# Last batch's closing pass: gated partial result computed ahead of the final output-projection pair, with earlier result loads and a PSUM-direct last product

A Trainium2 kernel in raw Bass, reviewed for correctness before it was run.

## The reference

~~~python
import numpy as np
import jax
import jax.numpy as jnp
def _softmax(x, axis=-1):
    return jax.nn.softmax(x, axis=axis)
def _gelu(x):
    return jax.nn.gelu(x, approximate=True)
def _silu(x):
    return jax.nn.silu(x)
def _sigmoid(x):
    return jax.nn.sigmoid(x)
def _layernorm(x, axis=-1, eps=1e-05):
    m = jnp.mean(x, axis=axis, keepdims=True)
    v = jnp.var(x, axis=axis, keepdims=True)
    return (x - m) / jnp.sqrt(v + eps)
def _scatter_add(tgt, idx, src, axis=0):
    return tgt.at[idx].add(src)
def _segment_sum(src, seg, n):
    return jax.ops.segment_sum(src, seg, n)
kernel_name = 'mk_recurrent_d1_jaxref_r4_df7796'
def setup_inputs(seed: int=0):
    np.random.seed(seed)
    _w = jnp.asarray
    def _L0_attn_setup():
        import jax, jax.numpy as jnp
        import numpy as np
        import math
        B, S, DM = (1, 512, 1024)
        H, HKV, HD = (32, 8, 128)
        EPS = 1e-06
        NEG_INF = -1e+30
        def _alibi_slopes(n_heads: int) -> np.ndarray:
            start = 2 ** (-2 ** (-(math.log2(n_heads) - 3)))
            return np.array([start * start ** i for i in range(n_heads)], dtype=np.float32)
        def _rmsnorm(t, w):
            tf = t.astype(jnp.float32)
            inv = jax.lax.rsqrt(jnp.mean(tf * tf, axis=-1, keepdims=True) + EPS)
            return (tf * inv * w).astype(t.dtype)
        key = jax.random.key(seed)
        ks = jax.random.split(key, 5)
        std = 0.02
        return {'x': jax.random.normal(ks[0], (B, S, DM), dtype=jnp.float32), 'Wq': jax.random.normal(ks[1], (H * HD, DM), dtype=jnp.float32) * std, 'Wk': jax.random.normal(ks[2], (HKV * HD, DM), dtype=jnp.float32) * std, 'Wv': jax.random.normal(ks[3], (HKV * HD, DM), dtype=jnp.float32) * std, 'Wo': jax.random.normal(ks[4], (H * HD, DM), dtype=jnp.float32).T * (std / math.sqrt(2 * 32)), 'q_norm_w': jnp.ones((HD,), dtype=jnp.float32), 'k_norm_w': jnp.ones((HD,), dtype=jnp.float32)}
    _L0_attn_in = _L0_attn_setup()
    def _L0_ffn_setup():
        import jax, jax.numpy as jnp
        import numpy as np
        B_, S, D_IN, D_OUT = (4, 512, 1024, 1024)
        N, RANK, ALPHA = (8, 16, 32)
        SCALE = ALPHA / RANK
        key = jax.random.key(seed)
        kx, ka, kb, kw, kbias = jax.random.split(key, 5)
        x = jax.random.normal(kx, (B_, S, D_IN), dtype=jnp.float32)
        lora_A = jax.random.normal(ka, (N, RANK, D_IN), dtype=jnp.float32) * (1.0 / np.sqrt(D_IN))
        lora_B = jax.random.normal(kb, (N, D_OUT, RANK), dtype=jnp.float32) * (1.0 / np.sqrt(RANK))
        W = jax.random.normal(kw, (D_OUT, D_IN), dtype=jnp.float32) * (1.0 / np.sqrt(D_IN))
        bias = jax.random.normal(kbias, (D_OUT,), dtype=jnp.float32) * 0.01
        lora_weights = jnp.full((N,), 1.0 / N, dtype=jnp.float32)
        return {'x': x, 'lora_A': lora_A, 'lora_B': lora_B, 'W': W, 'bias': bias, 'lora_weights': lora_weights}
    _L0_ffn_in = _L0_ffn_setup()
    _d = {'L0_attn_x': _L0_attn_in['x'], 'L0_attn_Wq': _L0_attn_in['Wq'], 'L0_attn_Wk': _L0_attn_in['Wk'], 'L0_attn_Wv': _L0_attn_in['Wv'], 'L0_attn_Wo': _L0_attn_in['Wo'], 'L0_attn_q_norm_w': _L0_attn_in['q_norm_w'], 'L0_attn_k_norm_w': _L0_attn_in['k_norm_w'], 'L0_ffn_lora_A': _L0_ffn_in['lora_A'], 'L0_ffn_lora_B': _L0_ffn_in['lora_B'], 'L0_ffn_W': _L0_ffn_in['W'], 'L0_ffn_bias': _L0_ffn_in['bias'], 'L0_ffn_lora_weights': _L0_ffn_in['lora_weights']}
    _x0 = _d['L0_attn_x']
    _d['L0_attn_x'] = jax.random.normal(jax.random.fold_in(jax.random.key(seed), 1), (4, 512, 1024), dtype=_x0.dtype)
    del _x0
    return _d
def reference(L0_attn_x, L0_attn_Wq, L0_attn_Wk, L0_attn_Wv, L0_attn_Wo, L0_attn_q_norm_w, L0_attn_k_norm_w, L0_ffn_lora_A, L0_ffn_lora_B, L0_ffn_W, L0_ffn_bias, L0_ffn_lora_weights):
    def _L0_attn_ref(x, Wq, Wk, Wv, Wo, q_norm_w, k_norm_w):
        import jax, jax.numpy as jnp
        import numpy as np
        import math
        B, S, DM = (1, 512, 1024)
        H, HKV, HD = (32, 8, 128)
        EPS = 1e-06
        NEG_INF = -1e+30
        def _alibi_slopes(n_heads: int) -> np.ndarray:
            start = 2 ** (-2 ** (-(math.log2(n_heads) - 3)))
            return np.array([start * start ** i for i in range(n_heads)], dtype=np.float32)
        def _rmsnorm(t, w):
            tf = t.astype(jnp.float32)
            inv = jax.lax.rsqrt(jnp.mean(tf * tf, axis=-1, keepdims=True) + EPS)
            return (tf * inv * w).astype(t.dtype)
        b, s, _ = x.shape
        G = H // HKV
        q = (x @ Wq.T).reshape(b, s, H, HD).transpose(0, 2, 1, 3)
        k = (x @ Wk.T).reshape(b, s, HKV, HD).transpose(0, 2, 1, 3)
        v = (x @ Wv.T).reshape(b, s, HKV, HD).transpose(0, 2, 1, 3)
        q = _rmsnorm(q, q_norm_w)
        k = _rmsnorm(k, k_norm_w)
        qg = q.reshape(b, HKV, G, s, HD)
        scores = jnp.einsum('bkgqd,bksd->bkgqs', qg, k) / math.sqrt(HD)
        slopes = jnp.asarray(_alibi_slopes(H)).reshape(HKV, G)
        pos = jnp.arange(s, dtype=jnp.float32)
        rel = pos[None, :] - pos[:, None]
        bias = jnp.where(rel > 0, NEG_INF, slopes[:, :, None, None] * rel)
        attn = jax.nn.softmax(scores + bias[None], axis=-1)
        out = jnp.einsum('bkgqs,bksd->bkgqd', attn, v)
        out = out.reshape(b, H, s, HD).transpose(0, 2, 1, 3).reshape(b, s, H * HD)
        return out @ Wo.T
    def _L0_ffn_ref(x, lora_A, lora_B, W, bias, lora_weights):
        import jax, jax.numpy as jnp
        import numpy as np
        B_, S, D_IN, D_OUT = (4, 512, 1024, 1024)
        N, RANK, ALPHA = (8, 16, 32)
        SCALE = ALPHA / RANK
        h = jnp.einsum('bsd,nrd->nbsr', x, lora_A)
        coef = (SCALE * lora_weights)[:, None, None]
        lora_out = jnp.einsum('nbsr,nor->bso', h, lora_B * coef)
        base = jnp.einsum('bsd,od->bso', x, W) + bias
        return base + lora_out
    x = L0_attn_x
    xn = _layernorm(x, axis=-1)
    s = _L0_attn_ref(xn, L0_attn_Wq, L0_attn_Wk, L0_attn_Wv, L0_attn_Wo, L0_attn_q_norm_w, L0_attn_k_norm_w)
    g = _silu(_L0_ffn_ref(xn, L0_ffn_lora_A, L0_ffn_lora_B, L0_ffn_W, L0_ffn_bias, L0_ffn_lora_weights))
    x = x + s * g
    return x
_drawn_inputs = setup_inputs
def setup_inputs(seed=0):
    import zlib
    import numpy as np
    out = dict(_drawn_inputs(seed))
    spreads = {'L0_attn_q_norm_w': (1.0, 0.6),
     'L0_attn_k_norm_w': (1.0, 0.6),
     'L0_ffn_lora_weights': (0.125, 0.6)}
    factors = {'L0_ffn_bias': 186.427}
    for name, (base, spread) in spreads.items():
        noise = np.random.default_rng([zlib.crc32(name.encode()), seed]).standard_normal(out[name].shape)
        drawn = base * np.exp(spread * noise) if base else spread * noise
        out[name] = jnp.asarray(drawn.astype(out[name].dtype))
    for name, factor in factors.items():
        out[name] = (out[name] * factor).astype(out[name].dtype)
    return out
~~~

## The kernel before

This version passed the check below.

Parts that the change does not touch are left out, as marked.

~~~python
from contextlib import ExitStack
import concourse.bass as bass
from concourse import mybir
ALU = mybir.AluOpType
ACT = mybir.ActivationFunctionType
F32 = mybir.dt.float32
F32R = mybir.dt.float32r
P = 128
BATCH, S, D = 4, 512, 1024
H, HKV, HD = 32, 8, 128
G = H // HKV
NT = S // P
NK = D // P
TILE = 1024
PW = P * NT * (NT + 1) // 2
RMS_EPS, LN_EPS = 1e-6, 1e-5
LORA_SCALE = 2.0
MASKED = -1e38
NG = BATCH * HKV
NH = NG * G
NV = NH
HALF = 448
COL = {"q0": 0, "q1": 128, "k": 256, "gate": 384, "q2": 512, "q3": 640, "v": 768}
NP = 7
HW = 2 * NP
P1, P2, P6, P7, P4, P5, P3 = range(NP)
UNIT = [(P1, P2), (P6, P7), (P4,), (P5, P3)]
FRESH = (P1, P6, P4, P5)
CHAINED = {P2: P1, P7: P6, P3: P5}
FILLS = [P1, P2, P7, P4, P6, P5, P3]
FILL_AT = {P1: (0, 0), P2: (0, 512), P7: (2, 0), P4: (2, 512), P6: (2, 0), P5: (0, 0), P3: (0, 512)}
FILL_SUM = {P7: 1, P6: 2, P5: 3, P3: 4}
KEPT = [P1, P2, P3, P5, P7, P4, P6]
DIRECT = 2 * P3
ON_DVE = 2 * P7
P_AT = [P * i * (i + 1) // 2 for i in range(NT)]
PT_AT = [sum(S - P * m for m in range(k)) for k in range(NT)]
# ... lines 38 to 68 left out
TURNS = turn_order()
TR = {key: i for i, key in enumerate(TURNS)}
LO = {key: i for i, key in enumerate(k for k in TURNS if k[0] != "z")}
PROJS = proj_order()
PJ = {key: i for i, key in enumerate(PROJS)}
# ... lines 74 to 79 left out
def build_layer(nc, x_tok, x_first, xT, wa, wo, wT, lora_a, lora_bt, lw, ffn_b, qw, kw, rel, slopes,
                ident, outT):
    with ExitStack() as ctx:
        def sb(name, shape, dt=F32):
            return ctx.enter_context(nc.sbuf_tensor(name, shape, dt))
        def ps(name):
            return ctx.enter_context(nc.psum_tensor(name, [P, 512], F32))
        def sem(name):
            return ctx.enter_context(nc.semaphore(name))
        weff = nc.dram_tensor("weff", [NK, P, TILE], F32).ap()
        wo_in = nc.dram_tensor("wo_in", [HKV * 4, P, TILE], F32).ap()
        wu = nc.dram_tensor("wu", [HKV * HW, P, 2 * HALF], F32).ap()
        gate_dram = nc.dram_tensor("gate_dram", [2 * NK, P, S], F32).ap()
        xtok = sb("xtok", [P, NT, D])
        xh, xl = sb("xh", [P, NP, 4, 256], F32R), sb("xl", [P, NP, 4, 256], F32R)
        acc = sb("acc", [P, NK, S])
        wh, wl = sb("wh", [P, 4, 2, HALF], F32R), sb("wl", [P, 4, 2, HALF], F32R)
        wb_hi, wb_lo = sb("wb_hi", [P, 2, TILE], F32R), sb("wb_lo", [P, 2, TILE], F32R)
# ... lines 98 to 117 left out
        mv = sb("mv", [P, NT, 2])
        proj_ps = [ps("proj0"), ps("proj1")]
        sc_ps = [ps("sc0"), ps("sc1")]
        tr_ps = [ps("tr0"), ps("tr1"), ps("tr2")]
# ... lines 122 to 127 left out
        x0_in = [sem(f"x0_in{t}") for t in range(NT)]
        wt_in = [sem(f"wt_in{k}") for k in range(NK)]
        weff_out = [sem("weff_out0"), sem("weff_out1")]
        prep_in, prep_bst = [sem("prep_in0"), sem("prep_in1")], [sem("prep_bst0"), sem("prep_bst1")]
        prep_tst = [sem("prep_tst0"), sem("prep_tst1")]
        w_in = [sem(f"w_in{i}") for i in range(4)]
        b_in = [sem("b_in0"), sem("b_in1")]
        gate_out = sem("gate_out")
        fin_in = [sem(f"fin_in{i}") for i in range(4)]
        res_out = [sem(f"res_out{i}") for i in range(4)]
        u_done, w_half = sem("u_done"), sem("w_half")
        out_done, s_done, tr_done, pv_done, weff_done = (
            sem(n) for n in ("out_done", "s_done", "tr_done", "pv_done", "weff_done"))
        u_act, w_hi_done, wb_hi_done = sem("u_act"), sem("w_hi_done"), sem("wb_hi_done")
        exp_done, tr_hi, ot_hi, v_hi_done = (sem(n) for n in ("exp_done", "tr_hi", "ot_hi", "v_hi_done"))
        gate_cols = sem("gate_cols")
        sq_done, ln_done, r0_done = sem("sq_done"), sem("ln_done"), sem("r0_done")
        z_free, gate_exp, lora_hi = sem("z_free"), sem("gate_exp"), sem("lora_hi")
        ln_log, ln_r0 = sem("ln_log"), sem("ln_r0")
        w_ready, wb_ready, bias_ready, v_ready = (
            sem(n) for n in ("w_ready", "wb_ready", "bias_ready", "v_ready"))
        sum_ready, slope_ready, lora_ready, fin_done = (
            sem(n) for n in ("sum_ready", "slope_ready", "lora_ready", "fin_done"))
        u_dve, scored, rs_ready, prob_ready, tr_free, ot_free, out_free = (
            sem(n) for n in ("u_dve", "scored", "rs_ready", "prob_ready", "tr_free", "ot_free", "out_free"))
        w_first = sem("w_first")
        newton, k_ready, q_ready = sem("newton"), sem("k_ready"), sem("q_ready")
        gate_step, gate_ready = sem("gate_step"), sem("gate_ready")
        qkw_step, qkw_ready, lora_scaled, weff_ready = (
            sem(n) for n in ("qkw_step", "qkw_ready", "lora_scaled", "weff_ready"))
        ln_stat, ln_newton, ln_ready, ln_var = (
            sem(n) for n in ("ln_stat", "ln_newton", "ln_ready", "ln_var"))
        fin_step = sem("fin_step")
        prep_t = [sem("prep_t0"), sem("prep_t1")]
        passed = sem("passed")
        CONSTS = 3
        def flat(t, f32=False):
            ap = t[:]
            if len(ap.shape) == 3:
                ap = ap.rearrange("p a n -> p (a n)")
            elif len(ap.shape) == 4:
                ap = ap.rearrange("p a b n -> p (a b n)")
            return ap.bitcast(F32) if f32 else ap
        def prep_place(g, h):
            if (g, h) == (0, 1):
                return misc[:]
            return flat(acc if (g, h) in ((0, 0), (1, 0)) else xtok)
        def prep_tile(g, h, a, c):
            at = 2 * a + c
            return prep_place(g, h)[:, at * 896:at * 896 + 896].rearrange("p (k n) -> p k n", k=2)
        def wt_slot(half, k):
            if half == 1:
                return flat(xtok)[:, 512 * k:512 * k + 512]
            return flat(raw)[:, 512 * k:512 * k + 512] if k < 7 else flat(acc)[:, 3584:4096]
        lora_a_raw, lora_b_raw = misc[:, 0:TILE], misc[:, TILE:2 * TILE]
        lora_a_hi, lora_a_lo = flat(qT_hi), flat(qT_lo)
        lora_b_hi, lora_b_lo = wb_hi[:, 1, :], wb_lo[:, 1, :]
        def result_slots(b, c):
            if b + 1 == BATCH and c >= 4:
                if c == 7:
                    return e_buf[:], z_buf[:]
# ... lines 189 to 203 left out
        def _(sp):
            def load_w(w):
                if w >= HW * NG:
                    return
                n, at = divmod(w, HW)
# ... lines 209 to 271 left out
            def store_gate_rows(half):
                for k in range(NK):
                    sp.wait_ge(weff_ready, half * NK + k + 1)
                    sp.dma_start(weff.rearrange("c d (k o) -> d c k o", k=NK)[:, 4 * half:4 * half + 4, k, :],
                                 wt_slot(half, k).rearrange("p (c o) -> p c o", o=P)
                                 ).then_inc(weff_out[half], 16)
            def store_gate(n):
                b, g = divmod(n, HKV)
                sp.wait_ge(gate_ready, n + 1)
                sp.dma_start(gate_dram[b % 2 * NK + g], z_buf[:]).then_inc(gate_out, 16)
            def load_result(b, half):
                if half == 0 and b + 1 < BATCH:
                    sp.wait_ge(tr_done, TR["x", b + 1, 2 * NP - 1] + 1)
                sp.wait_ge(gate_out, 16 * (HKV * b + 4 * half + 4))
                for c in range(4 * half, 4 * half + 4):
                    x, gate = result_slots(b, c)
                    if b + 1 < BATCH or half == 0:
                        need(sp, res_out[c % 4], 16 * (2 * b + half))
                    sp.dma_start(x, xT[b * NK + c]).then_inc(fin_in[c % 4], 16)
                    sp.dma_start(gate, gate_dram[b % 2 * NK + c]).then_inc(fin_in[c % 4], 16)
            def store_result(b, half):
                for c in range(4 * half, 4 * half + 4):
                    sp.wait_ge(fin_done, b * NK + c + 1)
                    sp.dma_start(outT[b * NK + c], result_slots(b, c)[0]).then_inc(res_out[c % 4], 16)
            for t in range(NT):
                sp.dma_start(xtok[:, t, :], x_first[:, t, :]).then_inc(x0_in[t], 16)
            load_gate_rows(0)
            load_weights(0, 0)
            sp.wait_ge(lora_ready, 2)
            load_weights(0, 1)
            store_gate_rows(0)
# ... lines 303 to 336 left out
            def step(n, j):
# ... lines 338 to 342 left out
                if j == 0:
                    if g == 1 and ending is not None:
                        store_result(ending, 1)
                    if n + 1 < HKV:
                        store_sums(n + 1, 1)
                    load_product(n + 1, P6)
                    load_product(n + 1, P7)
                    if new is not None:
                        sp.wait_ge(prep_tst[1], 16 * new)
                        load_weights(new, 0)
                        load_gate_weights(new, 0)
                    if n == 6:
                        load_x(1)
                if j == 1:
                    if new is not None:
                        store_halves(new, 0)
                    load_product(n + 1, P4)
                    if g == 0 and ending is not None:
                        store_result(ending, 0)
                    load_product(n + 1, P5)
                if j == 2:
                    if g == 0 and ending is not None:
                        load_result(ending, 1)
                    if new is not None:
                        store_sums(new, 0)
                    load_product(n + 1, P3)
                    if new is not None:
                        sp.wait_ge(prep_tst[0], 16 * (new + 1))
                        load_weights(new, 1)
                        load_gate_weights(new, 1)
                    if n + 1 == NG:
                        load_result(b, 0)
                if j == 3:
                    if new is not None:
                        store_halves(new, 1)
                    load_product(n + 2, P1)
                    load_product(n + 2, P2)
                    store_gate(n)
                    if g == 3 and 0 < b < BATCH - 1:
                        load_x(b + 1)
                    if g == 7 and b + 1 < BATCH:
                        load_result(b, 0)
            for n in range(NG):
                for j in range(G):
                    step(n, j)
            load_b(NV - 1)
            load_result(BATCH - 1, 1)
            store_result(BATCH - 1, 0)
            store_result(BATCH - 1, 1)
            for i in range(4):
                sp.wait_ge(res_out[i], 16 * 2 * BATCH)
            sp.wait_ge(gate_out, 16 * NG)
            for h in range(2):
                sp.wait_ge(weff_out[h], 16 * NK)
                sp.wait_ge(prep_bst[h], 32 * HKV)
                sp.wait_ge(prep_tst[h], 16 * HKV)
        @block.tensor
        def _(pe):
            def three(out, hi_l, lo_l, hi_r, lo_r, first, last, onto=False):
                pe.matmul(out, hi_l, hi_r, start=first, stop=False, skip_group_check=onto)
                pe.matmul(out, hi_l, lo_r, start=False, stop=False, skip_group_check=onto)
                return pe.matmul(out, lo_l, hi_r, start=False, stop=last, skip_group_check=onto)
            def proj_bank(key):
                at = PJ[key]
                if at >= 2:
                    old = PROJS[at - 2]
                    if old[0] == "o":
                        pe.wait_ge(out_free, 4 * old[1] + old[2] + 1)
                    elif old[2] == P1:
                        pe.wait_ge(u_act, u_act_count(old[1], P2, old[3]))
                    else:
                        ended = {P6: P7, P4: P4, P5: P3}[old[2]]
                        pe.wait_ge(u_dve, u_dve_count(old[1], ended, old[3]))
                return proj_ps[at % 2]
            def turn_bank(key):
                at = TR[key]
                if at >= 3:
                    old = TURNS[at - 3]
                    if old[0] == "z":
                        pe.wait_ge(z_free, old[1] + 1)
                    else:
                        pe.wait_ge(tr_free, LO[old] + 1)
                return tr_ps[at % 3]
            def piece(n, p, t):
                if p in FRESH:
                    bank = proj_bank(("u", n, p, t))
                else:
                    bank = proj_ps[PJ["u", n, CHAINED[p], t] % 2]
                    if p == P2:
                        pe.wait_ge(u_act, u_act_count(n, P1, t))
# ... lines 433 to 438 left out
                for h in range(2):
                    w = HW * n + 2 * p + h
                    if t == 0 and w < ON_DVE:
                        pe.wait_ge(w_first, w + 1)
                    elif t == 0:
                        pe.wait_ge(w_ready, w + 1 - ON_DVE)
                    for i in range(2):
                        k = 2 * h + i
                        mm = three(bank[:, 0:HALF], xh[:, p, k, tok], xl[:, p, k, tok],
                                   wh[:, w % 4, i, :], wl[:, w % 4, i, :],
                                   p in FRESH and k == 0, k == 3, p in CHAINED)
# ... lines 450 to 452 left out
            def turn_x(key):
# ... lines 454 to 456 left out
                if p in FILL_SUM:
                    pe.wait_ge(sum_ready, 4 * b + FILL_SUM[p])
                else:
                    pe.wait_ge(ln_ready, 4 * b + (4 if p == P4 else 2))
                bank = turn_bank(key)
                for i in range(2):
                    for t in range(2):
                        c = col + (2 * (f % 2) + i) * P
                        mm = pe.transpose(bank[:, i * 256 + t * P:i * 256 + t * P + P],
                                          xtok[:, row + t, c:c + P], ident_sb[:])
                mm.then_inc(tr_done, 1)
# ... lines 468 to 511 left out
            def out_proj(v, c):
                bank = proj_bank(("o", v, c))
                pair = v % 4 // 2
                for hh in range(2):
                    w = slice(hh * 512 + c * P, hh * 512 + c * P + P)
                    mm = three(bank[:], wb_hi[:, v % 2, w], wb_lo[:, v % 2, w],
                               o_hi[:, pair, hh, :], o_lo[:, pair, hh, :], hh == 0, hh == 1)
                mm.then_inc(out_done, 1)
            def merge_gate(half, k):
                n = half * NK + k
# ... lines 522 to 526 left out
            for f in range(4):
                turn_x(("x", 0, f))
            pe.wait_ge(lora_ready, 2)
            for k in range(NK):
                merge_gate(0, k)
# ... lines 532 to 603 left out
        def _(act):
# ... lines 605 to 640 left out
            def take_piece(n, p, t):
                act.wait_ge(u_done, u_count(n, p, t))
                act.activation(raw[:, t + 2 if p == P1 else t, 0:HALF],
                               proj_ps[PJ["u", n, P1, t] % 2][:, 0:HALF], ACT.Copy).then_inc(u_act, 1)
            def squares(heads, row, turn):
                need(act, sq_done, turn - 1)
# ... lines 647 to 838 left out
        def _(pool):
# ... lines 840 to 861 left out
            def bias_of(m):
# ... lines 863 to 866 left out
                pool.tensor_scalar(bias_sb[:, m % 2, :], rel_sb[:], slope[:, m % H:m % H + 1], None,
                                   ALU.mult).then_inc(bias_ready, 1)
            def values_lo(n):
                pool.wait_ge(v_hi_done, n + 1)
                pool.tensor_tensor(v_lo[:], raw[:, :, COL["v"]:COL["v"] + HD], v_hi[:], ALU.subtract
                                   ).then_inc(v_ready, 1)
            def x_sum(b, what):
                r11, r12 = xtok[:, 0:2, 0:512], xtok[:, 0:2, 512:1024]
                r21, r22 = xtok[:, 2:4, 0:512], xtok[:, 2:4, 512:1024]
                if what == P7:
                    pool.wait_ge(ln_ready, 4 * b + 4)
                    pool.tensor_tensor(r21, r11, r21, ALU.subtract).then_inc(sum_ready, 1)
                if what == P6:
                    pool.wait_ge(sum_ready, 4 * b + 1)
                    pool.wait_ge(tr_done, TR["x", b, 5] + 1)
                    pool.tensor_tensor(r21, r22, r21, ALU.subtract).then_inc(sum_ready, 1)
                if what == P5:
                    pool.wait_ge(sum_ready, 4 * b + 2)
                    pool.wait_ge(tr_done, TR["x", b, 1] + 1)
                    pool.tensor_tensor(r11, r21, r11, ALU.add).then_inc(sum_ready, 1)
                if what == P3:
                    pool.wait_ge(tr_done, TR["x", b, 3] + 1)
                    pool.tensor_tensor(r12, r12, r21, ALU.subtract).then_inc(sum_ready, 1)
            def weight_sums(g, h):
                b11, b12, b21, b22 = (prep_tile(g, h, a, c) for a in range(2) for c in range(2))
# ... lines 892 to 899 left out
            pool.wait_ge(lora_hi, 1)
            pool.tensor_tensor(lora_a_lo, lora_a_raw, lora_a_hi, ALU.subtract).then_inc(lora_ready, 1)
            pool.wait_ge(lora_hi, 2)
            pool.tensor_tensor(lora_b_lo, lora_b_raw, lora_b_hi, ALU.subtract).then_inc(lora_ready, 1)
            pool.wait_ge(const_in, 16 * CONSTS)
            for i, (width, factor) in enumerate(((4, 2.0 ** -1), (8, 2.0 ** -2), (16, 2.0 ** -4))):
                need(pool, slope_ready, i)
                pool.tensor_scalar(slope[:, width:2 * width], slope[:, 0:width], factor, None, ALU.mult
                                   ).then_inc(slope_ready, 1)
            wait_alone(pool, slope_ready, 3)
            for p in (P7, P6, P5, P3):
                x_sum(0, p)
# ... lines 912 to 919 left out
            def step(n, j):
                b, g = divmod(n, HKV)
                m, v = 4 * n + j, 4 * n + j - 2
                next_x = b + 1 if b + 1 < BATCH else None
                bias_of(m + 1)
                low_b(v + 1)
                if (g, j) == (6, 3) and next_x is not None and b > 0:
                    x_sum(next_x, P7)
                if (g, j) == (7, 0) and next_x is not None:
                    x_sum(next_x, P6)
                if j == 0:
                    values_lo(n)
                if (g, j) == (7, 0) and next_x is not None:
                    x_sum(next_x, P5)
                if (g, j) == (7, 1) and next_x is not None:
                    x_sum(next_x, P3)
                if j in (1, 3) and n + 2 < HKV:
                    weight_sums(n + 2, j // 2)
                if g == 0 and b > 0 and j in (1, 3):
                    finish(b - 1, j // 2)
                low_product(*[(n + 1, P6), (n + 1, P4), (n + 1, P3), (n + 2, P1)][j])
                if (g, j) == (6, 3) and b == 0:
                    x_sum(1, P7)
                if j != 2:
                    low_product(*[(n + 1, P7), (n + 1, P5), None, (n + 2, P2)][j])
            def finish(b, half):
                for c in range(4 * half, 4 * half + 4):
                    x, gate = result_slots(b, c)
                    pool.wait_ge(fin_step, b * NK + c + 1)
                    pool.tensor_tensor(x, x, gate, ALU.add).then_inc(fin_done, 1)
            for n in range(NG):
                for j in range(G):
                    step(n, j)
            low_b(NV - 1)
            for half in range(2):
                finish(BATCH - 1, half)
        @block.vector
        def _(dve):
            def newton_step(b):
                r, t, x = rinv_x[:], tmp_x[:], var_x[:]
                dve.tensor_tensor(t, r, r, ALU.mult).then_inc(ln_newton, 1)
                dve.wait_ge(ln_newton, 5 * b + 1)
                dve.tensor_tensor(t, t, x, ALU.mult).then_inc(ln_newton, 1)
                dve.wait_ge(ln_newton, 5 * b + 2)
                dve.tensor_scalar(t, t, -0.5, 1.5, ALU.mult, ALU.add).then_inc(ln_newton, 1)
                dve.wait_ge(ln_newton, 5 * b + 3)
                dve.tensor_tensor(r, r, t, ALU.mult).then_inc(ln_newton, 1)
                dve.wait_ge(ln_newton, 5 * b + 4)
                dve.scalar_tensor_tensor(out=shift_x[:], in0=mv[:, :, 0], scalar=-1.0, in1=r, op0=ALU.mult,
                                         op1=ALU.mult).then_inc(ln_newton, 1)
            def ln_stats(b, tiles):
                if b > 0 and 0 in tiles:
                    dve.wait_ge(x_in, 16 * b)
                for t in tiles:
                    if b == 0:
                        dve.wait_ge(x0_in[t], 16)
                    for i in range(2):
                        ins = dve.bn_stats(bn[:, t, 6 * i:6 * i + 6], xtok[:, t, 512 * i:512 * i + 512])
                if 3 not in tiles:
                    return
                ins.then_inc(ln_stat, 1)
# ... lines 981 to 984 left out
                dve.wait_ge(ln_stat, 2 * b + 2)
                dve.tensor_scalar(var_x[:], mv[:, :, 1], LN_EPS, None, ALU.add).then_inc(ln_var, 1)
            def ln_factors(b):
                dve.wait_ge(ln_r0, b + 1)
                newton_step(b)
            def row_factors(n, part):
# ... lines 991 to 993 left out
                r, t, x = rinv[:, at], tmp[:, at], ss[:, at]
                dve.tensor_tensor(t, r, r, ALU.mult).then_inc(newton, 1)
                dve.wait_ge(newton, 3 * chain + 1)
                dve.scalar_tensor_tensor(out=t, in0=x, scalar=HD * RMS_EPS, in1=t, op0=ALU.add,
                                         op1=ALU.mult).then_inc(newton, 1)
                dve.wait_ge(newton, 3 * chain + 2)
                dve.scalar_tensor_tensor(out=t, in0=t, scalar=3.0, in1=r, op0=ALU.subtract,
                                         op1=ALU.mult).then_inc(newton, 1)
                dve.wait_ge(newton, 3 * chain + 3)
            def scale_rows(head):
                at = (("q0", "q1", "k", "q2", "q3").index(head)) * 4
                r = raw[:, :, COL[head]:COL[head] + HD]
                dve.scalar_tensor_tensor(out=r, in0=r, scalar=-0.5,
                                         in1=tmp[:, at:at + 4].unsqueeze(2).to_broadcast([P, NT, HD]),
                                         op0=ALU.mult, op1=ALU.mult
                                         ).then_inc(k_ready if head == "k" else q_ready, 1)
            def take_lo(key, dst, hi, src=None, scale=None):
                dve.wait_ge(tr_hi, LO[key] + 1)
                bank = tr_ps[TR[key] % 3][:]
                bank = bank if src is None else bank[:, src]
                if scale is None:
                    dve.tensor_tensor(dst, bank, hi, ALU.subtract).then_inc(tr_free, 1)
                else:
                    dve.scalar_tensor_tensor(out=dst, in0=bank, scalar=scale, in1=hi, op0=ALU.mult,
# ... lines 1018 to 1029 left out
            def take_piece(n, p, t):
                first = p if p in FRESH else CHAINED[p]
                bank = proj_ps[PJ["u", n, first, t] % 2][:, 0:HALF]
                left, right = slice(0, HALF), slice(HALF, 2 * HALF)
                dst, src = {P6: (raw[:, t, right], raw[:, t + 2, left]),
# ... lines 1035 to 1038 left out
                dve.wait_ge(u_done, u_count(n, p, t))
                dve.tensor_tensor(dst, src, bank, ALU.add).then_inc(u_dve, 1)
            def score_max(m, i):
                w = P * (i + 1)
                wait_alone(dve, s_done, 4 * m + i + 1)
                dve.tensor_tensor_reduce(prob[:, P_AT[i]:P_AT[i] + w], sc_ps[i % 2][:, 0:w],
                                         bias_sb[:, m % 2, S - w:S], -1.0, 3e38,
                                         ALU.add, ALU.min, negmax[:, i:i + 1]).then_inc(scored, 1)
            def row_sums_inverse(m):
                dve.wait_ge(exp_done, 4 * m + 4)
                dve.reciprocal(rs_inv[:], rowsum[:]).then_inc(rs_ready, 1)
            def head_out(m):
                o = (slice(None), m % 4 // 2, m % 2, slice(None))
                dve.wait_ge(ot_hi, m + 1)
                dve.tensor_tensor(o_lo[o], ot_ps[:], o_hi[o], ALU.subtract).then_inc(ot_free, 1)
            def add_out(v, c):
                if not 0 <= v:
                    return
                bank = proj_ps[PJ["o", v, c] % 2][:]
                a = acc[:, v % 2 * 4 + c, :]
                dve.wait_ge(out_done, 4 * v + c + 1)
                if (v, c) == (0, 0):
                    dve.wait_ge(prep_tst[0], 32)
                if v % 32 < 2:
                    dve.tensor_copy(a, bank).then_inc(out_free, 1)
                else:
                    dve.tensor_tensor(a, a, bank, ALU.add).then_inc(out_free, 1)
            def gate_sum(n):
                dve.wait_ge(gate_exp, n + 1)
                dve.tensor_scalar(e_buf[:], e_buf[:], 1.0, None, ALU.add).then_inc(gate_step, 1)
            def gate_inverse(n, quarter):
                e = e_buf[:, quarter * P:(quarter + 1) * P]
                if quarter == 0:
                    dve.wait_ge(gate_step, 2 * n + 1)
                ins = dve.reciprocal(e, e)
                if quarter == 3:
                    ins.then_inc(gate_step, 1)
            def gate_product(n):
                dve.wait_ge(gate_step, 2 * n + 2)
                dve.tensor_tensor(z_buf[:], z_buf[:], e_buf[:], ALU.mult).then_inc(gate_ready, 1)
            def result(b, c):
                gate = result_slots(b, c)[1]
                dve.wait_ge(out_free, 4 * (32 * b + 30 + c // 4) + c % 4 + 1)
                dve.wait_ge(fin_in[c % 4], 32 * (2 * b + c // 4 + 1))
                dve.tensor_tensor(gate, gate, acc[:, c, :], ALU.mult).then_inc(fin_step, 1)
            def weight_sum(g, h, p):
                b11, b12, b21, b22 = (prep_tile(g, h, a, c) for a in range(2) for c in range(2))
                if p == P5:
                    dve.wait_ge(prep_bst[h], 32 * (g + 1))
                    dve.tensor_tensor(b11, b12, b11, ALU.subtract).then_inc(prep_t[h], 1)
                if p == P7:
                    dve.tensor_tensor(b12, b22, b12, ALU.subtract).then_inc(prep_t[h], 1)
                if p == P6:
                    dve.wait_ge(prep_t[h], 4 * g + 1)
                    dve.tensor_tensor(b22, b22, b11, ALU.subtract).then_inc(prep_t[h], 1)
                if p == P4:
                    dve.wait_ge(prep_t[h], 4 * g + 3)
                    dve.tensor_tensor(b21, b21, b22, ALU.subtract).then_inc(prep_t[h], 1)
            def weight_sums(g, h):
                for p in (P5, P7, P6, P4):
                    weight_sum(g, h, p)
            def low_first(p):
                a, c = {P1: (0, 0), P2: (1, 0), P6: (1, 1)}[p]
                for h in range(2):
                    w = 2 * p + h
                    dve.wait_ge(w_hi_done, w + 1)
                    dve.tensor_tensor(wl[:, w % 4], prep_tile(0, h, a, c), wh[:, w % 4], ALU.subtract
                                      ).then_inc(w_first, 1)
            def merge_gate(half, k):
# ... lines 1108 to 1110 left out
                w = wt_slot(half, k)
                dve.tensor_tensor(w, w, merge_ps[n % 3][:], ALU.add).then_inc(weff_ready, 1)
            dve.memset(eps_sb[:], HD * RMS_EPS)
            ln_stats(0, range(NT))
            dve.wait_ge(lora_in[1], 16)
            dve.wait_ge(lw_in, 16 * 8)
            dve.tensor_scalar(lora_b_raw, lora_b_raw, lw_sb[:, 0:1], LORA_SCALE, ALU.mult, ALU.mult
                              ).then_inc(lora_scaled, 1)
            ln_factors(0)
            dve.wait_ge(const_in, 16 * CONSTS)
            dve.tensor_tensor(qkw[:], qw_sb[:], kw_sb[:], ALU.mult).then_inc(qkw_step, 1)
            dve.wait_ge(qkw_step, 1)
            dve.tensor_scalar(qkw[:], qkw[:], float(HD) ** 0.5, None, ALU.mult).then_inc(qkw_ready, 1)
            for f in range(4):
                x_lo(("x", 0, f))
# ... lines 1126 to 1160 left out
            def step(n, j):
                b, g = divmod(n, HKV)
                m, v = 4 * n + j, 4 * n + j - 2
                more, next_x = n + 1 < NG, b + 1 < BATCH
                ending = g == 0 and b > 0
                dve.wait_ge(bias_ready, m + 1)
                score_max(m, 0)
                score_max(m, 1)
                if j == 3 and more:
                    scale_rows("q0")
                score_max(m, 2)
                score_max(m, 3)
                row_sums_inverse(m)
                if n == 0 and j == 0:
                    weight_sums(1, 0)
                if m > 0:
                    head_out(m - 1)
                if j == 0:
                    queries_lo(n, 1)
                if j == 1:
                    queries_lo(n, 2)
                    queries_lo(n, 3)
                if j == 3 and more:
                    keys_lo(n + 1)
                    queries_lo(n + 1, 0)
                if j == 0:
                    row_factors(n, 1)
                    scale_rows("q2")
                    scale_rows("q3")
                    if n == 0:
                        weight_sums(1, 1)
                late_gate = g == 7 and next_x
                pieces, fills = unit_pieces(n, j), x_fills(n, j)
                turned = []
                for i, u in enumerate(pieces):
                    p, t = u[1:]
                    if p not in (P1, P2):
                        take_piece(*u)
                    if turned:
                        x_lo(turned.pop(0))
                    if fills:
                        turned.append(fills.pop(0))
                    if (j, p, t) == (0, P2, 0):
                        gate_sum(n)
                    if j == 1 and g == ln_group(b + 1) and next_x:
                        ln_stats(b + 1, (i,))
                    if j == 1 and ending:
                        result(b - 1, i)
                    if j == 1 and late_gate:
                        gate_inverse(n, i)
                    if j == 3 and ending:
                        result(b - 1, 4 + i)
                    if (j, p, t) == (3, P5, 0):
                        scale_rows("q1")
                if j == 0 and not more:
                    gate_sum(n)
                if j == 0 and not late_gate:
                    for quarter in range(4):
                        gate_inverse(n, quarter)
                turned += fills
                if turned:
                    x_lo(turned.pop(0))
                add_out(v, 0)
                if turned:
                    x_lo(turned.pop(0))
                if j == 2 and more:
                    row_factors(n + 1, 0)
                if j == 2 and g == ln_group(b + 1) and next_x:
                    ln_factors(b + 1)
                add_out(v, 1)
                if turned:
                    x_lo(turned.pop(0))
                for k in range(3):
                    probs_lo(m, k)
                if j == 2 and more:
                    scale_rows("k")
                if j == 1:
                    gate_product(n)
                add_out(v, 2)
                probs_lo(m, 3)
                add_out(v, 3)
            for n in range(NG):
                for j in range(G):
                    step(n, j)
            head_out(NH - 1)
            for half in range(2):
                for c in range(4):
                    add_out(NV - 2 + half, c)
                    result(BATCH - 1, 4 * half + c)
def kernel(**inputs):
    import numpy as np
    import concourse.bacc as bacc
    from concourse.bass_utils import run_bass_kernel_spmd
    def f(name):
        return np.asarray(inputs[name])
    x = f("L0_attn_x")
    x_tok = x.reshape(BATCH, NT, P, D).transpose(0, 2, 1, 3)
    wq = f("L0_attn_Wq").T.reshape(2, 4, P, HKV, 2, 256)
    wk = f("L0_attn_Wk").T.reshape(2, 4, P, HKV, 1, HD)
    wv = f("L0_attn_Wv").T.reshape(2, 4, P, HKV, 1, HD)
    wkv = np.concatenate([wk, wv], axis=-1)
    wa = np.concatenate([wkv, wq], axis=4).transpose(3, 4, 0, 2, 1, 5).reshape(HKV * 6, P, TILE)
    wo = f("L0_attn_Wo").T.reshape(HKV, 2, 2, HD, 2, 512).transpose(0, 1, 4, 3, 2, 5)
    key = np.arange(S)[None, :] - np.arange(P)[:, None] - (S - P)
    start = 2.0 ** (-2.0 ** (-2.0))
    arrays = {
        "x_tok": np.roll(x_tok, -1, axis=0),
        "x_first": x_tok[0],
        "xT": x.transpose(0, 2, 1).reshape(BATCH * NK, P, S),
        "wa": wa,
        "wo": wo.reshape(HKV * 4, P, TILE),
# ... lines 1272 to 1279 left out
        "slopes": np.tile(np.array([start * start ** i for i in range(G)], np.float32), (P, 1)),
# ... lines 1281 to 1284 left out
    args = [nc.dram_tensor(k, v.shape, F32, kind="ExternalInput").ap() for k, v in arrays.items()]
    outT = nc.dram_tensor("outT", (BATCH * NK, P, S), F32, kind="ExternalOutput").ap()
    build_layer(nc, *args, outT)
    got = run_bass_kernel_spmd(nc, [arrays], core_ids=[0]).results[0]["outT"]
    return np.ascontiguousarray(got.reshape(BATCH, D, S).transpose(0, 2, 1))
~~~

## The change

The change shortens the tail after the last head. For the last batch it multiplies the output accumulated through projections 124 and 125 by the gate early, and Pool adds that product to `x`. The last two projections, 126 and 127, then go straight from PSUM through a gate multiply to the final add, without passing through `acc`. To allow this, the last gate is stored one step sooner and both halves of the final `x` and gate loads are issued in step j = 2 of the last group.

~~~diff
--- before.py
+++ after.py
@@ -145,10 +145,10 @@
         z_free, gate_exp, lora_hi = sem("z_free"), sem("gate_exp"), sem("lora_hi")
         ln_log, ln_r0 = sem("ln_log"), sem("ln_r0")
         w_ready, wb_ready, bias_ready, v_ready = (
             sem(n) for n in ("w_ready", "wb_ready", "bias_ready", "v_ready"))
-        sum_ready, slope_ready, lora_ready, fin_done = (
-            sem(n) for n in ("sum_ready", "slope_ready", "lora_ready", "fin_done"))
+        sum_ready, slope_ready, lora_ready, fin_done, base_done = (
+            sem(n) for n in ("sum_ready", "slope_ready", "lora_ready", "fin_done", "base_done"))
         u_dve, scored, rs_ready, prob_ready, tr_free, ot_free, out_free = (
             sem(n) for n in ("u_dve", "scored", "rs_ready", "prob_ready", "tr_free", "ot_free", "out_free"))
         w_first = sem("w_first")
         newton, k_ready, q_ready = sem("newton"), sem("k_ready"), sem("q_ready")
@@ -156,9 +156,9 @@
         qkw_step, qkw_ready, lora_scaled, weff_ready = (
             sem(n) for n in ("qkw_step", "qkw_ready", "lora_scaled", "weff_ready"))
         ln_stat, ln_newton, ln_ready, ln_var = (
             sem(n) for n in ("ln_stat", "ln_newton", "ln_ready", "ln_var"))
-        fin_step = sem("fin_step")
+        fin_step, base_step = sem("fin_step"), sem("base_step")
         prep_t = [sem("prep_t0"), sem("prep_t1")]
         passed = sem("passed")
         CONSTS = 3
         def flat(t, f32=False):
@@ -370,24 +370,26 @@
                         sp.wait_ge(prep_tst[0], 16 * (new + 1))
                         load_weights(new, 1)
                         load_gate_weights(new, 1)
                     if n + 1 == NG:
+                        store_gate(n)
                         load_result(b, 0)
+                        load_result(b, 1)
                 if j == 3:
                     if new is not None:
                         store_halves(new, 1)
                     load_product(n + 2, P1)
                     load_product(n + 2, P2)
-                    store_gate(n)
+                    if n + 1 < NG:
+                        store_gate(n)
                     if g == 3 and 0 < b < BATCH - 1:
                         load_x(b + 1)
                     if g == 7 and b + 1 < BATCH:
                         load_result(b, 0)
             for n in range(NG):
                 for j in range(G):
                     step(n, j)
             load_b(NV - 1)
-            load_result(BATCH - 1, 1)
             store_result(BATCH - 1, 0)
             store_result(BATCH - 1, 1)
             for i in range(4):
                 sp.wait_ge(res_out[i], 16 * 2 * BATCH)
@@ -405,9 +407,11 @@
             def proj_bank(key):
                 at = PJ[key]
                 if at >= 2:
                     old = PROJS[at - 2]
-                    if old[0] == "o":
+                    if old[0] == "o" and old[1] >= NV - 2:
+                        pe.wait_ge(fin_step, NK * (BATCH - 1) + 4 * (old[1] - NV + 2) + old[2] + 1)
+                    elif old[0] == "o":
                         pe.wait_ge(out_free, 4 * old[1] + old[2] + 1)
                     elif old[2] == P1:
                         pe.wait_ge(u_act, u_act_count(old[1], P2, old[3]))
                     else:
@@ -939,19 +943,30 @@
                     finish(b - 1, j // 2)
                 low_product(*[(n + 1, P6), (n + 1, P4), (n + 1, P3), (n + 2, P1)][j])
                 if (g, j) == (6, 3) and b == 0:
                     x_sum(1, P7)
+                if j == 3 and n + 1 == NG:
+                    for c in range(4):
+                        add_base(c)
                 if j != 2:
                     low_product(*[(n + 1, P7), (n + 1, P5), None, (n + 2, P2)][j])
+            def add_base(c):
+                x = result_slots(BATCH - 1, c)[0]
+                pool.wait_ge(base_step, c + 1)
+                pool.tensor_tensor(x, x, acc[:, c, :], ALU.add).then_inc(base_done, 1)
             def finish(b, half):
                 for c in range(4 * half, 4 * half + 4):
                     x, gate = result_slots(b, c)
+                    if b + 1 == BATCH:
+                        pool.wait_ge(base_done, c + 1)
                     pool.wait_ge(fin_step, b * NK + c + 1)
                     pool.tensor_tensor(x, x, gate, ALU.add).then_inc(fin_done, 1)
             for n in range(NG):
                 for j in range(G):
                     step(n, j)
             low_b(NV - 1)
+            for c in range(4, NK):
+                add_base(c)
             for half in range(2):
                 finish(BATCH - 1, half)
         @block.vector
         def _(dve):
@@ -1080,8 +1095,19 @@
                 gate = result_slots(b, c)[1]
                 dve.wait_ge(out_free, 4 * (32 * b + 30 + c // 4) + c % 4 + 1)
                 dve.wait_ge(fin_in[c % 4], 32 * (2 * b + c // 4 + 1))
                 dve.tensor_tensor(gate, gate, acc[:, c, :], ALU.mult).then_inc(fin_step, 1)
+            def base(c):
+                dve.wait_ge(out_free, 4 * (NV - 4 + c // 4) + c % 4 + 1)
+                dve.wait_ge(fin_in[c % 4], 32 * (2 * (BATCH - 1) + c // 4 + 1))
+                dve.tensor_tensor(acc[:, c, :], acc[:, c, :], result_slots(BATCH - 1, c)[1], ALU.mult
+                                  ).then_inc(base_step, 1)
+            def last_result(c):
+                v, gate = NV - 2 + c // 4, result_slots(BATCH - 1, c)[1]
+                bank = proj_ps[PJ["o", v, c % 4] % 2][:]
+                dve.wait_ge(base_step, c + 1)
+                dve.wait_ge(out_done, 4 * v + c % 4 + 1)
+                dve.tensor_tensor(gate, gate, bank, ALU.mult).then_inc(fin_step, 1)
             def weight_sum(g, h, p):
                 b11, b12, b21, b22 = (prep_tile(g, h, a, c) for a in range(2) for c in range(2))
                 if p == P5:
                     dve.wait_ge(prep_bst[h], 32 * (g + 1))
@@ -1189,8 +1215,11 @@
                     scale_rows("q3")
                     if n == 0:
                         weight_sums(1, 1)
                 late_gate = g == 7 and next_x
+                if j == 3 and not more:
+                    for c in range(4):
+                        base(c)
                 pieces, fills = unit_pieces(n, j), x_fills(n, j)
                 turned = []
                 for i, u in enumerate(pieces):
                     p, t = u[1:]
@@ -1242,12 +1271,12 @@
             for n in range(NG):
                 for j in range(G):
                     step(n, j)
             head_out(NH - 1)
-            for half in range(2):
-                for c in range(4):
-                    add_out(NV - 2 + half, c)
-                    result(BATCH - 1, 4 * half + c)
+            for c in range(4, NK):
+                base(c)
+            for c in range(NK):
+                last_result(c)
 def kernel(**inputs):
     import numpy as np
     import concourse.bacc as bacc
     from concourse.bass_utils import run_bass_kernel_spmd
~~~

## The check

The check is the build for the chip, then a run in the instruction-level simulator with its race detector on. The run must end, and the outputs must be finite and agree with the reference within bounds. The ways it can end:

A. it passes
B. a data race: two accesses to the same memory (SBUF, PSUM or DRAM) that nothing orders, a PSUM bank conflict among them
C. a semaphore race: a wait that different increments can meet, or an increment or clear that is not ordered with a wait and can change what the wait sees
D. deadlock or hang: instructions wait on each other for ever, whether the build finds the cycle, the simulator stops, or the run times out
E. NaN or inf turns up in an output or on the way
F. wrong values: finite, but they differ from the reference by more than the check allows
G. a read of memory that was never written or still holds another tile's data, or an access out of bounds
H. the build refuses the kernel: no space, an operand or instruction that the hardware rules do not allow, or a check of the builder such as low-precision accumulation
I. the chip stops the program with an error

## The review, before the run

**Algebra.** The old result was `x + gate*(acc + last)`. The new one is `x + gate*acc + gate*last`. `base` covers v = 124 for c 0..3 and v = 125 for c 4..7; `last_result` covers v = 126 and 127. These match the slots `v % 2 * 4 + c`. Only rounding changes.

**`acc`.** `base(c)` waits `out_free` at `4*(NV-4+c//4)+c%4+1`, which is 497..500 and then 501..504. `add_out(124, …)` runs at j = 2 and `add_out(125, …)` at j = 3, so `base(0..3)` early in j = 3 and `base(4..7)` in the tail both follow their adds. `out_free` now ends at 504. The largest visible remaining wait is 504, and PE's largest on that branch is for ("o",125,3), also 504.

**PSUM banks.** ("o",126,0) and ("o",126,1) reuse banks of v = 125 and wait `out_free` 503 and 504. ("o",126,2) waits `fin_step` 24+0+1 = 25. `result` gives 24 increments over three batches, and `last_result(0)` gives the 25th. ("o",127,2) waits 29, given by `last_result(4)`. Each read waits `out_done` 4v+c%4+1. PE and DVE never hold one bank together.

**Gate and `x` slots.** `base` reads `gate` and `last_result` overwrites it, after `base_step >= c+1`. Pool's `add_base` waits `base_step`, whose producer waited `fin_in` for both loads, so the `x` load is covered. `finish` waits `base_done` and `fin_step` before its add. `store_result` still waits `fin_done`. Each new semaphore is incremented by one engine, eight times, in order.

**Early `store_gate(31)`.** It waits `gate_ready` 32, produced by `gate_product(31)` in DVE's j = 1. With `late_gate` false for the last batch, the inverse is finished in j = 0. `load_result(3,1)` then waits `gate_out` 512, so `z_buf` has been stored. `e_buf` had its last read before `gate_ready`, so slot c = 7 is free. The j = 3 call is guarded, so the store happens once.

**Slots c = 4..6.** Their definition is not shown. They used to be loaded after `load_b(NV - 1)` and are now loaded once `gate_out` reaches 512. Six 512-wide pieces fit `raw`, which is laid out much as in `wt_slot`. For n = 31 the last readers of `raw` are the q2/q3 transposes and the v split. DVE's `queries_lo(31,3)` and `head_out(124)` precede `gate_product(31)`, so `gate_ready` orders them. No group 32 writes `raw`. If the slots were in a softmax buffer this would race, but the old placement would have been doubtful too.

**Shared `fin_in[c%4]`.** This deserves the least trust. Half 0 takes the count to 224 and half 1 to 256, and now both are issued back to back. `base(0)` waits 224 while half-1 loads may be in flight. The Trainium skill's DMA page says two DMAs in flight on one semaphore can satisfy an intermediate wait early. However, the earlier version also had no explicit wait on `fin_in` between the halves: it skipped `res_out`, and its DVE wait on 224 was likewise concurrent with half 1. It passed, so issue order on the SP queue seems to be accepted. On silicon, separate semaphores would be safer.

**Deadlock.** Of the other engines' work, SP at j = 2 waits for nothing later than j = 1. `base(0..3)` needs those loads. Pool's j = 3 wait needs `base`, and then `low_b(127)` follows. PE's v = 127 needs `low_b(127)` and `fin_step`. In the DVE tail, `base(4..7)` depends only on its own adds and the half-1 loads. There is no cycle.

**Other.** Shapes are [128, 512] fp32 throughout. Pool touches SBUF only. Each DVE product has at most one PSUM input. Two more semaphores appear affordable.

A 64%, B 11%, C 15%, D 4%, E 1%, F 2%, G 1%, H 1%, I 1%.

Forecast: A

## The result

The version failed with a semaphore race.

~~~text
SemaphoreRace: DVE (I-34560) waits for semaphore $136 fin_in0 >= 224, which can be met by SP (I-1912) (incremented it to 208), SP (I-1913) (incremented it to 224) and also by SP (I-1924) (incremented it to 240), SP (I-1925) (incremented it to 256): on hardware the wait may pass after either.
~~~

## The repair

A later version passed the same check. Against the failing version:

~~~diff
--- before.py
+++ after.py
@@ -128,18 +128,19 @@
         x0_in = [sem(f"x0_in{t}") for t in range(NT)]
         wt_in = [sem(f"wt_in{k}") for k in range(NK)]
         weff_out = [sem("weff_out0"), sem("weff_out1")]
         prep_in, prep_bst = [sem("prep_in0"), sem("prep_in1")], [sem("prep_bst0"), sem("prep_bst1")]
         prep_tst = [sem("prep_tst0"), sem("prep_tst1")]
         w_in = [sem(f"w_in{i}") for i in range(4)]
         b_in = [sem("b_in0"), sem("b_in1")]
         gate_out = sem("gate_out")
         fin_in = [sem(f"fin_in{i}") for i in range(4)]
+        fin_last = [sem(f"fin_last{i}") for i in range(4)]
         res_out = [sem(f"res_out{i}") for i in range(4)]
         u_done, w_half = sem("u_done"), sem("w_half")
         out_done, s_done, tr_done, pv_done, weff_done = (
             sem(n) for n in ("out_done", "s_done", "tr_done", "pv_done", "weff_done"))
         u_act, w_hi_done, wb_hi_done = sem("u_act"), sem("w_hi_done"), sem("wb_hi_done")
         exp_done, tr_hi, ot_hi, v_hi_done = (sem(n) for n in ("exp_done", "tr_hi", "ot_hi", "v_hi_done"))
         gate_cols = sem("gate_cols")
         sq_done, ln_done, r0_done = sem("sq_done"), sem("ln_done"), sem("r0_done")
         z_free, gate_exp, lora_hi = sem("z_free"), sem("gate_exp"), sem("lora_hi")
@@ -281,20 +282,21 @@
                 sp.dma_start(gate_dram[b % 2 * NK + g], z_buf[:]).then_inc(gate_out, 16)
             def load_result(b, half):
                 if half == 0 and b + 1 < BATCH:
                     sp.wait_ge(tr_done, TR["x", b + 1, 2 * NP - 1] + 1)
                 sp.wait_ge(gate_out, 16 * (HKV * b + 4 * half + 4))
                 for c in range(4 * half, 4 * half + 4):
                     x, gate = result_slots(b, c)
                     if b + 1 < BATCH or half == 0:
                         need(sp, res_out[c % 4], 16 * (2 * b + half))
-                    sp.dma_start(x, xT[b * NK + c]).then_inc(fin_in[c % 4], 16)
-                    sp.dma_start(gate, gate_dram[b % 2 * NK + c]).then_inc(fin_in[c % 4], 16)
+                    landed = fin_last if b + 1 == BATCH and half == 1 else fin_in
+                    sp.dma_start(x, xT[b * NK + c]).then_inc(landed[c % 4], 16)
+                    sp.dma_start(gate, gate_dram[b % 2 * NK + c]).then_inc(landed[c % 4], 16)
             def store_result(b, half):
                 for c in range(4 * half, 4 * half + 4):
                     sp.wait_ge(fin_done, b * NK + c + 1)
                     sp.dma_start(outT[b * NK + c], result_slots(b, c)[0]).then_inc(res_out[c % 4], 16)
             for t in range(NT):
                 sp.dma_start(xtok[:, t, :], x_first[:, t, :]).then_inc(x0_in[t], 16)
             load_gate_rows(0)
             load_weights(0, 0)
             sp.wait_ge(lora_ready, 2)
@@ -1092,19 +1094,22 @@
                 dve.wait_ge(gate_step, 2 * n + 2)
                 dve.tensor_tensor(z_buf[:], z_buf[:], e_buf[:], ALU.mult).then_inc(gate_ready, 1)
             def result(b, c):
                 gate = result_slots(b, c)[1]
                 dve.wait_ge(out_free, 4 * (32 * b + 30 + c // 4) + c % 4 + 1)
                 dve.wait_ge(fin_in[c % 4], 32 * (2 * b + c // 4 + 1))
                 dve.tensor_tensor(gate, gate, acc[:, c, :], ALU.mult).then_inc(fin_step, 1)
             def base(c):
                 dve.wait_ge(out_free, 4 * (NV - 4 + c // 4) + c % 4 + 1)
-                dve.wait_ge(fin_in[c % 4], 32 * (2 * (BATCH - 1) + c // 4 + 1))
+                if c < 4:
+                    dve.wait_ge(fin_in[c], 32 * (2 * (BATCH - 1) + 1))
+                else:
+                    dve.wait_ge(fin_last[c % 4], 32)
                 dve.tensor_tensor(acc[:, c, :], acc[:, c, :], result_slots(BATCH - 1, c)[1], ALU.mult
                                   ).then_inc(base_step, 1)
             def last_result(c):
                 v, gate = NV - 2 + c // 4, result_slots(BATCH - 1, c)[1]
                 bank = proj_ps[PJ["o", v, c % 4] % 2][:]
                 dve.wait_ge(base_step, c + 1)
                 dve.wait_ge(out_done, 4 * v + c % 4 + 1)
                 dve.tensor_tensor(gate, gate, bank, ALU.mult).then_inc(fin_step, 1)
             def weight_sum(g, h, p):
~~~

## Which parts matter

Each of these was run through the same check:

- only the part of the repair at lines 137 to 137 (from `res_out = [sem(f"res_out{i}") for i in range(4)]`) of the failing version: failed with a semaphore race, as before
- the repair without its part at lines 290 to 291 (from `sp.dma_start(x, xT[b * NK + c]).then_inc(fin_in[c % 4], 16)`) of the failing version: failed with a semaphore race, as before
- the repair without its part at lines 1101 to 1101 (from `dve.wait_ge(fin_in[c % 4], 32 * (2 * (BATCH - 1) + c // 4 + 1))`) of the failing version: deadlocked ("DeadlockException: Deadlock detected! / simulate(): machine quiescent with 34 timeline(s) still parked — deadlock: /   core 0 I-1937: parked on SemWait { wait: SyncWait { sync_type: semaphore, id: 178, ant_name: Some("fin_done"), wait_mode: sem_ge_imm, wait_value: Some(25), wait_reg: None }, receive_overhead_ns: 0 }")

## Why

**The fault.** `load_result` signals both loads of a tile on `fin_in[c % 4]`, so tiles c = 0 and c = 4 share `fin_in[0]`. Each half of each batch adds two DMAs of 16, which is 32. Three batches bring it to 192. `load_result(3, 0)` takes it to 208 and 224, and `load_result(3, 1)` takes it to 240 and 256. These are the four values in the message.

`base(0)` waits `32 * (2 * (BATCH - 1) + c // 4 + 1)` = 32 * 7 = 224. It is the only DVE wait on `fin_in[0]` for 224, because `result` is now called only for earlier batches.

**What orders the halves elsewhere.** `need(sp, res_out[c % 4], 16 * (2 * b + half))` keeps a half's loads behind the store of the previous half. That store waits for `fin_done`. `fin_done` follows `fin_step`, and `fin_step` follows DVE's `fin_in` wait. The guard `if b + 1 < BATCH or half == 0` drops this `need` for the last batch's half 1.

**What the change did.** In j = 2 of the last group, SP now runs `load_result(b, 0)` and then `load_result(b, 1)`. The only wait between them is `gate_out` at 16 * 32 = 512. It needs the store of gate 31, whose data DVE finishes in j = 1. `base(0)` stands in DVE's j = 3, and nothing makes SP wait for it. The half-1 loads can therefore be in flight while DVE waits for 224, and their increments can meet that wait. The same arithmetic holds for `fin_in[1]` to `fin_in[3]`; the tool named only the first.

**The repair.** The last batch's half 1 signals `fin_last[c % 4]`. `fin_in` then ends at 224, so `base(0..3)` waits for its full total. `base(4..7)` waits for 32 on `fin_last`, the full total of its own two loads. This cures the race: each wait now needs every load it covers.

The runs show how the parts depend on each other:
- The declaration alone fails as before.
- Without the `landed` choice in `load_result`, half 1 still counts on `fin_in`, and the race stays.
- Without the new wait in `base`, the run deadlocks.

In that deadlock, DVE's code has `base(0..3)`, then `base(4)`, then `last_result(0)`. Pool has `add_base(4)` before `finish`. SP has `store_result(BATCH - 1, 0)` after the loads. `base(4)` waits for `fin_in[0]` at 256, which now stops at 224. Pool's `add_base(4)` then lacks `base_step` 5, so `finish` never raises `fin_done` from 24. SP's `store_result(3, 0)` stays at `fin_done` 25, the parked wait in the message.

No line of the repair is unrelated. The algebra, the PSUM bank waits and the early `store_gate` were left as they were, and the later version passed with them.

**Not settled.** Before the change, the half-1 load stood after `load_b(NV - 1)`, whose waits are not printed. Why the checker accepted that placement cannot be read from the evidence.

## On a chip

Yes, it could. The Trainium skill's DMA page says that when two DMAs in flight share one semaphore, the later one's early engine completions can fill the earlier one's count, and it reports stale reads seen on trn2. Here DVE's `base` could multiply by a gate tile that has not fully landed, and Pool could add to an `x` tile that has not fully landed; how often is not shown.

## The review in hindsight

The review found the place and the numbers. It named the shared `fin_in[c%4]` as deserving least trust, gave 224 and 256, and cited the rule that forbids the pattern. It then forecast a pass with C at 15%.

The wrong step is: "It passed, so issue order on the SP queue seems to be accepted." It rested on "its DVE wait on 224 was likewise concurrent with half 1". That was inferred without the waits of `load_b(NV - 1)`, which stood before the half-1 load and are not printed. A pass of the earlier version does not show that the checker accepts two loads counting on one semaphore during a partial wait. The skill page the review cited says that on a chip such a wait can pass early.

The printed code was enough to show that the order was missing. The `need(sp, res_out[c % 4], …)` line leads back to DVE's wait in every half after the first, except the last batch's half 1. After the change, only `gate_out` 512 stands between the two `load_result` calls. That wait depends on DVE's j = 1, while `base(0)` waits in j = 3. With no line ordering the wait at 224 before the increments to 240 and 256, the suspicion was still open.

## What to carry to other kernels

When a change issues a load earlier, check the semaphore it signals as well as the buffer it fills. For each wait below the semaphore's final count, find what keeps the later increments from meeting that wait in place of those it counts. A guard that skips a buffer-reuse wait may also remove the only ordering for the count. If loads that different waits cover can be in flight together, give each wait's loads their own semaphore, and change the increments and the waits together; changing one side alone raced or deadlocked here.
